# A change to a kernel

A Trainium2 kernel in raw Bass. Each change is traced through the code before it is run; then its result is given, and at the end why.

## The inputs

From the reference program:

~~~python
kernel_name = 'mk_gnn_preln_d4_gnn_r32_810ac8'
~~~

The reference program's inputs, by name, type and shape:

~~~text
x: float32 [3125, 64]
src: int32 [103125]
dst: int32 [103125]
edge_attr_64: float32 [103125, 64]
edge_attr_8: float32 [103125, 8]
edge_weight: float32 [103125]
L0_gnn_W: float32 [64, 64]
L0_gnn_a: float32 [1, 128]
L0_gnn_ln_gamma: float32 [64]
L0_gnn_ln_beta: float32 [64]
L1_gnn_Wk1: float32 [64, 64]
L1_gnn_Wk2: float32 [64, 64]
L1_gnn_Wk3: float32 [64, 576]
L1_gnn_Wv1: float32 [64, 64]
L1_gnn_Wv2: float32 [64, 64]
L1_gnn_Wv3: float32 [64, 576]
L1_gnn_W_logit: float32 [128, 4]
L1_gnn_W_out: float32 [576, 64]
L2_gnn_W: float32 [64, 64]
L2_gnn_a_src: float32 [64]
L2_gnn_a_dst: float32 [64]
L2_gnn_b: float32 [64]
L3_gnn_attn_w: float32 [128]
~~~

## The kernel

This version passes the check below. Parts that the changes do not touch are left out, as marked.

~~~python
from contextlib import ExitStack, contextmanager
import concourse.bass as bass
from concourse import mybir
P = 128
N, D, E = 3125, 64, 103125
NB = -(-N // P)
NP = NB * P
W = 808
K = 4
T = W // K
TW = K * P
S = 8
# ... lines 13 to 15 left out
COLS = 512
NJ = -(-N // COLS)
CROW = 3126
CSIZE = P * NB * CROW
DUMP = NP * N + 1
BEFORE = 2048.0
BIG = 1.0e30
EPS = 1e-5
HEADS = ((0, 10), (10, 28), (28, 46), (46, 64))
# ... lines 25 to 31 stand in the diff
    def ran(self, ins):
        ins.then_inc(self.sem, 1)
        self.n += 1
    def settle(self):
        if self.var is None:
            if self.n:
                self.eng.wait_ge(self.sem, self.n)
        else:
            self.eng.wait_ge(self.sem, self.var + self.n)
    def do(self, ins):
        self.ran(ins)
        self.settle()
    @contextmanager
    def loop(self, trips, steps):
        n = self.n
        with self.eng.Fori(0, trips) as i:
            self.var = i * steps
            yield i
            assert self.n - n == steps, (self.n - n, steps)
        self.var, self.n = None, n + trips * steps
def build(nc, x_in, src_in, dst_in, dst_before, dst_after, ea64, ea8, ew, w0, a0, gam, bet, wk1, wk2, wk3, wv1, wv2, wv3,
          wlog, wout, w2, a2s, a2d, b2, aw3, const, pair_weights, out):
    F32, BF16, I32 = mybir.dt.float32, mybir.dt.bfloat16, mybir.dt.int32
    ALU, ACT, AX = mybir.AluOpType, mybir.ActivationFunctionType, mybir.AxisListType.X
    c_flat = nc.dram_tensor("c_flat", (CSIZE, 1), F32).ap()
    c_zero_v = c_flat.rearrange("(p b f) o -> p b (f o)", p=P, b=NB)
    c_rows = c_flat[0:NP * N, :].rearrange("(b p f) o -> b p (f o)", b=NB, p=P)
# ... lines 59 to 70 stand in the diff
        def sem(name):
            return ctx.enter_context(nc.semaphore(name))
        cst = sb("cst", [P, C_ALL])
        ident = cst[:, C_ID:C_ID + P]
        dump = cst[:, C_DUMP:C_DUMP + KG]
        nid = cst[:, C_NID:C_NID + NB]
# ... lines 77 to 82 left out
        srci = sb("srci", [P, W], I32)
        dsti = sb("dsti", [P, W], I32)
        same_prev = sb("same_prev", [P, W])
        same_next = sb("same_next", [P, W])
# ... lines 87 to 92 stand in the diff
        vrep = sb("vrep", [D, 3, P])
        stat = sb("stat", [P, 4, NB])
        gamb = sb("gamb", [P, D])
# ... lines 96 to 103 left out
        cnt, cnt_in, row_f = (sb(n, [P, NB])[:, :] for n in ("cnt", "cnt_in", "row_f"))
# ... lines 105 to 125 left out
        zeros = cb(CROW)
# ... lines 127 to 151 left out
        agg = sb("agg", [P, NB, D + 1])
        idle = [m_row[:, i * (GW // 2):(i + 1) * (GW // 2)] for i in range(6)]
        idle += [agg[:, :, :].rearrange("p b f -> p (b f)")[:, i * (GW // 2):(i + 1) * (GW // 2)] for i in range(2)]
# ... lines 155 to 166 stand in the diff
            c.at = stage_at
            return c
        cs = stage()
        raw, square = cs(W * S), cs(W * S)
        parts = [[cs(W * S, BF16) for _ in range(3)], [cs(W * S, BF16) for _ in range(2)]]
# ... lines 172 to 181 stand in the diff
        bt = [cw(TW) for _ in range(4)]
# ... lines 183 to 191 stand in the diff
        fwd = [cm(W) for _ in range(4)]
        seg = cm(4 * W).rearrange("p (c h) -> p c h", h=4)
        c3 = stage()
        xs2 = [c3(K * D) for _ in range(2)]
        hv = [c3(TW) for _ in range(2)]
        xa = [c3(K * 2 * D) for _ in range(2)]
# ... lines 198 to 204 left out
        run = [c3(K * D) for _ in range(2)]
        got = c3(NB * D).rearrange("p (b f) -> p b f", b=NB)
        nfull = sb("nfull", [P, 2])
        repl = sb("repl", [P, D])
        gate_f, gate_b = sb("gate_f", [D, P]), sb("gate_b", [D, P])
        gate_m, gate_c = sb("gate_m", [4, P]), sb("gate_c", [4, P])
# ... lines 211 to 223 stand in the diff
        row_counted = sem("row_counted")
        rows_ready = sem("rows_ready")
        ln_var, ln_std, h_ready = sem("ln_var"), sem("ln_std"), sem("h_ready")
        ht_ps, ht_sb = sem("ht_ps"), sem("ht_sb")
        proj_ps, proj_sb, brow_ps, brow_sb = sem("proj_ps"), sem("proj_sb"), sem("brow_ps"), sem("brow_sb")
# ... lines 229 to 240 left out
        act_q, act_a = sem("act_q"), sem("act_a")
        table_out = sem("table_out")
        ea_in = [sem(f"ea_in{i}") for i in range(2)]
# ... lines 244 to 251 stand in the diff
            sem("h1_ps"), sem("h1_sb"), sem("h2k_ps"), sem("h2v_ps"), sem("h2k_sb"), sem("h2v_sb"))
        tb_ps, bt_sb, yk_ps, prod_sb, lg_ps, lg_sb = (
            sem("tb_ps"), sem("bt_sb"), sem("yk_ps"), sem("prod_sb"), sem("lg_ps"), sem("lg_sb"))
# ... lines 255 to 285 left out
        def _(sp):
            sp.dma_start(cst[:, :], const).then_inc(consts, 16)
            sp.dma_start(srci[:, :], src_in).then_inc(loaded, 16)
            sp.dma_start(dsti[:, :], dst_in).then_inc(loaded, 16)
# ... lines 290 to 295 left out
            sp.dma_start(wtmp[:, 0, :], w0).then_inc(wloaded, 16)
# ... lines 297 to 324 left out
            def load_pass(rows, tiles, arrived, used, base):
                n = len(tiles)
                def one(b, r, quarter=None, half=None):
# ... lines 328 to 331 left out
                    sp.dma_start(tiles[r % n], rows[bass.ds(b, 1), :, :].rearrange("o p f -> (o p) f")).then_inc(arrived[r % n], 16)
# ... lines 333 to 335 left out
            def load4(b, r):
                sp.dma_start(ctile4[r % 4], c_rows[bass.ds(b, 1), :, :].rearrange("o p f -> (o p) f")).then_inc(c4_in[r % 4], 16)
            def store_mask(b, r):
# ... lines 339 to 341 left out
                sp.dma_start(mask_rows[bass.ds(b, 1), :, :].rearrange("o p f -> (o p) f"), mask[r % 2]).then_inc(mask_out[r % 2], 16)
# ... lines 343 to 360 left out
            sp.dma_start(h_table[0:NP, :].rearrange("(b p) f -> p b f", p=P), h[:, :, :]).then_inc(table_out, 16)
# ... lines 362 to 365 left out
            sp.wait_ge(table_out, 32)
            sp.wait_ge(split_out, 16 * 6)
            barrier(sp, 3)
# ... lines 369 to 381 stand in the diff
            for s_ in range(S):
# ... lines 383 to 424 stand in the diff
            barrier(sp, 4)
            sp.dma_start(wedge, ew).then_inc(split_in, 16)
            barrier(sp, 5)
            sp.wait_ge(setup_p, 2)
            def p2_rows(t, par):
                sp.dma_start(xs2[par], xs_dump[:, bass.ds(t * (K * D), K * D)]).then_inc(tile_in[par], 16)
            def p2_hidden(t, par):
                for k in range(2):
                    sp.dma_start(hv[par][k * D:(k + 1) * D, :], hs_dump[bass.ds(t, 1), :, :].rearrange("o p f -> (o p) f")).then_inc(hidden_in[par], 16)
                    sp.dma_start(sht2[par][32 * k:32 * k + 3 * S, :], sh_rows[1, :, bass.ds(t * TW, TW)]).then_inc(hidden_in[par], 16)
            def p2_store(t, par):
                sp.wait_ge(run_sb, t + 1)
                sp.dma_start(run_v[:, bass.ds(t * (K * D), K * D)], run[par]).then_inc(run_out[par], 16)
# ... lines 438 to 472 left out
        def _(pool):
            pool.wait_ge(rows_ready, 1)
            for b in range(NB):
                if b >= 4:
                    pool.wait_ge(row_counted, b - 3)
                pool.indirect_dma_start(out=found[b % 4], out_offset=None, in_=dst_in,
                                        in_offset=bass.IndirectOffsetOnAxis(ap=row_i[:, b:b + 1], axis=0)).then_inc(row_found[b % 4], 16)
            pool.wait_ge(c_zeroed, 16 * NB)
            def scatter(g, par):
# ... lines 482 to 484 left out
                for k in range(KG):
                    pool.indirect_dma_start(out=c_flat, out_offset=bass.IndirectOffsetOnAxis(ap=cidx[par][:, k:k + 1], axis=0),
                                            in_=count[par][:, k:k + 1], in_offset=None,
                                            compute_op=ALU.add, oob_is_err=True).then_inc(scattered, 16)
                pool.wait_ge(scattered, (g + 1) * (16 * KG))
            with pool.Fori(0, (G - 1) // 2) as i:
                scatter(i * 2, 0)
                scatter(i * 2 + 1, 1)
# ... lines 493 to 500 stand in the diff
                if n is not None:
                    pool.wait_ge(xs_out[par], n * 16)
                    pool.wait_ge(u_ready, t - 1)
# ... lines 504 to 512 stand in the diff
            with pool.Fori(0, (T - 2) // 2) as i:
                for r in range(2):
# ... lines 515 to 520 left out
            def p2_xa(t, par, n):
# ... lines 522 to 531 left out
                pool.tensor_tensor(x0[par].rearrange("p (c f) -> p c f", c=K), i0[:, :, 0, :], ac[:, :, 0:1].to_broadcast([P, K, D]), ALU.mult).then_inc(xa_sb, 1)
# ... lines 533 to 539 left out
            pool.indirect_dma_start(out=run_rows, out_offset=bass.IndirectOffsetOnAxis(ap=first_end[:, 0:1], axis=0),
                                    in_=carryc[:, :], in_offset=None, compute_op=ALU.add, oob_is_err=True).then_inc(carry_out, 16)
            pool.wait_ge(carry_out, 16)
            for b in range(NB):
                pool.indirect_dma_start(out=got[:, b, :], out_offset=None, in_=run_rows,
                                        in_offset=bass.IndirectOffsetOnAxis(ap=end_i[:, b:b + 1], axis=0)).then_inc(sums_in, 16)
# ... lines 546 to 549 left out
        def _(pe):
# ... lines 551 to 553 left out
            pe.wait_ge(wloaded, 16 * 11)
            for k in range(2):
                last = pe.transpose(ps[1 + k][0:D, 0:D], wtmp[:, k, :], ident[0:D, 0:D])
            last.then_inc(setup_a, 1)
# ... lines 558 to 561 left out
            def node_stage(k, layer):
                pe.wait_ge(h_ready, layer + 1)
                for b in range(NB):
                    last = pe.transpose(ps[b // 4][0:D, (b % 4) * P:(b % 4 + 1) * P], h[:, b, :], ident)
                    if b % 4 == 3 or b == NB - 1:
                        last.then_inc(ht_ps, 1)
                pe.wait_ge(ht_sb, NJ * (k + 1))
                for b in range(NB):
                    last = pe.matmul(ps[b // 7][:, (b % 7) * (D + 2):(b % 7 + 1) * (D + 2)], ht[:, b * P:(b + 1) * P], main[:, k, :],
                                     start=True, stop=True)
                    if b % 7 == 6 or b == NB - 1:
                        last.then_inc(proj_ps, 1)
                for j in range(NJ):
                    if j == 4:
                        pe.wait_ge(proj_sb, 4 * (k + 1))
                    n = min(COLS, NP - j * COLS)
                    pe.matmul(ps[(4 + j) % 8][:, 0:n], vrep[:, k, :], ht[:, j * COLS:j * COLS + n], start=True, stop=True).then_inc(brow_ps, 1)
            def sums(base, rows):
                def body(b, par, i):
# ... lines 581 to 583 left out
                    for j in range(NJ):
                        n = min(COLS, N - j * COLS)
                        last = pe.matmul(ps[j][0:rows, 0:n], lw[par][:, 0:rows], ptile[par][:, j * COLS:j * COLS + n],
                                         start=isinstance(b, int) and b == 0, stop=isinstance(b, int) and b == NB - 1)
                    last.then_inc(pv_done, 1)
# ... lines 589 to 594 left out
            def back(k, rows):
                pe.wait_ge(ot_sb, NJ * (k + 1))
                pe.wait_ge(ot_clear, k + 1)
                for b in range(NB):
                    last = pe.transpose(ps[b // 7][:, (b % 7) * rows:(b % 7 + 1) * rows], ot[0:rows, b * P:(b + 1) * P], ident[0:rows, 0:rows])
# ... lines 600 to 605 stand in the diff
            barrier(pe, 2)
            barrier(pe, 3)
            pe.wait_ge(weights_in, 1)
            def p1(t, par, front, heavy, late, n, m=None):
                q = 1 - par
                wait = lambda s_, v: at(s_, v, pe)
                def guard():
                    if not isinstance(t, int):
                        fence(pe, pe_go)
                def tb(j):
                    wait(bt_sb, (t - 1) * 4 + j - 1)
                    if j == 0:
                        pe.wait_ge(sht_in[q], m * 32)
                    guard()
                    rows = slice(32 * (j % 2), 32 * (j % 2 + 1))
                    pe.matmul(ps[5 + j % 2][:, :], sel[rows, j, :], sht[q][rows, :], start=True, stop=True).then_inc(tb_ps, 1)
# ... lines 622 to 686 stand in the diff
            p1(3, 1, True, True, True, 2, 2)
            with pe.Fori(0, (T - 4) // 2) as i:
                for r in range(2):
                    p1(i * 2 + (4 + r), r, True, True, True, i + 3, i + (2 + r))
            p1(T, 0, False, True, True, None, T // 2)
            p1(T + 1, 1, False, False, True, None)
            barrier(pe, 4)
            def flip(n, out_rows, src, cols):
                pe.wait_ge(chain_d, n)
                pe.transpose(out_rows, src, ident[0:cols, 0:cols]).then_inc(chain_p, 1)
            flip(1, ps[0][0:4, 0:P], repl[:, 0:4], P)
            flip(2, ps[1][0:4, 0:P], repl[:, 4:8], P)
            for k in range(4):
                flip(3 + 2 * k, ps[2][0:4, 0:P], tail4[:, :], P)
                lo = 0 if k % 2 == 0 else 1
                flip(4 + 2 * k, ps[3][:, 0:4], chainr[0:4, lo:lo + P], 4)
            barrier(pe, 5)
            def p2(t, par, front, heavy, late, n=None):
                q = 1 - par
                wait = lambda s_, v: at(s_, v, pe)
                def guard():
                    if not isinstance(t, int):
                        fence(pe, pe_go)
                def tb(j, tile, v):
                    rows = slice(32 * (j % 2), 32 * (j % 2 + 1))
                    pe.matmul(ps[3 + j % 2][:, :], sel[rows, j, :], v[rows, :], start=True, stop=True).then_inc(tv_ps, 1)
                def y(j):
                    rows = slice(j % 2 * D, (j % 2 + 1) * D)
                    if j < 4:
                        last = pe.matmul(ps[5 + j % 2][:, :], v3[j][rows, :], hv[q][rows, :], start=True, stop=True)
                    else:
                        for half in range(2):
                            last = pe.matmul(ps[1][half * D:(half + 1) * D, 0:TW // 2], v3[4][rows, 0:D],
                                             hv[q][rows, half * (TW // 2):(half + 1) * (TW // 2)], start=True, stop=True)
                    last.then_inc(y_ps, 1)
                def om(j):
                    for k in range(2):
                        if j < 4:
                            last = pe.matmul(ps[2][k * D:(k + 1) * D, 0:TW // 2], wo[j], vt[j][:, k * (TW // 2):(k + 1) * (TW // 2)], start=j == 0, stop=False)
                        else:
                            last = pe.matmul(ps[2][k * D:(k + 1) * D, 0:TW // 2], wo[4 + k], vt[4], start=False, stop=True)
# ... lines 728 to 739 left out
                if front:
# ... lines 741 to 745 left out
                    for c in range(K):
                        last = pe.transpose(ps[0][:, c * P:(c + 1) * P], xa[par][:, ORDER[c] * P:(ORDER[c] + 1) * P], ident)
# ... lines 748 to 753 left out
                if late:
# ... lines 755 to 757 left out
                    for g in range(2):
                        last = pe.transpose(ps[7][:, g * P:(g + 1) * P], msgt[:, g * P:(g + 1) * P], ident)
# ... lines 760 to 792 left out
            for k, layer in enumerate((2, 3)):
                node_stage(1 + k, layer)
                pe.wait_ge(maxed, NB * (k + 1))
                for b in range(NB):
                    last = pe.transpose(ps[b // 4][:, (b % 4) * P:(b % 4 + 1) * P], big_m[:, b * P:(b + 1) * P], ident)
                    if b % 4 == 3 or b == NB - 1:
                        last.then_inc(mt_ps, 1)
                pe.wait_ge(mt_sb, NJ * (k + 1))
                for j in range(NJ):
                    n = min(COLS, NP - j * COLS)
                    pe.wait_ge(diag_sb, NJ * k + j + 1)
                    pe.matmul(ps[j][:, 0:n], ones[:, :], m_row[:, j * COLS:j * COLS + n], start=True, stop=True).then_inc(mrow_ps, 1)
# ... lines 805 to 809 left out
        def _(act):
# ... lines 811 to 813 left out
            def node_stage(k):
                for j in range(NJ):
                    n = min(COLS, NP - j * COLS)
                    act.wait_ge(ht_ps, NJ * k + j + 1)
                    act.activation(ht[:, j * COLS:j * COLS + n], ps[j][0:D, 0:n], ACT.Copy).then_inc(ht_sb, 1)
                for j in range(NJ):
                    n = min(COLS, NP - j * COLS)
                    act.wait_ge(brow_ps, NJ * k + j + 1)
                    act.activation(brow[:, j * COLS:j * COLS + n], ps[(4 + j) % 8][:, 0:n], ACT.Copy).then_inc(brow_sb, 1)
            def evac(k, rows):
                act.wait_ge(pv_done, NB * (k + 1))
# ... lines 825 to 832 stand in the diff
                if not (isinstance(b, int) and b < 2):
                    act.wait_ge(row_maxed, b - 1)
# ... lines 835 to 866 left out
            def keep_logits(t):
                at(lg_ps, t - 1, act)
# ... lines 869 to 885 stand in the diff
                wait(h2v_ps, t + 1)
                if n is not None:
                    act.wait_ge(hs_out[par], n)
                act.activation(h2v[par][0:D, :], ps[4][0:D, :], ACT.Gelu_apprx_tanh).then_inc(h2v_sb, 1)
            p1(0, 0, None, late=False)
            p1(1, 1, None, late=False)
# ... lines 892 to 904 left out
            def p2(t, par, front, late):
                wait = lambda s_, v: at(s_, v, act)
                if late:
                    wait(msg_ps, t - 1)
                    wait(msgx_ps, t - 2)
                    act.activation(msgt, ps[2][:, 0:TW // 2], ACT.Copy).then_inc(msg_sb, 1)
                if front:
                    wait(xa_ps, t + 1)
                    wait(dt_sb, (t - 1) * 4)
                    act.activation(xat[par], ps[0][:, :], ACT.Copy).then_inc(xat_sb, 1)
                    wait(vt_sb, (t - 1) * 5)
                    act.activation(x0t[par], ps[1][:, 0:TW // 2], ACT.Copy).then_inc(xat_sb, 1)
# ... lines 917 to 957 left out
        def _(dve):
            st = Steps(dve, dve_steps)
            do, ran, settle = st.do, st.ran, st.settle
            V = nc.vector
            def signal(s_):
                dve.drain().then_inc(s_, 1)
# ... lines 964 to 1015 left out
            def norm(src, dest, n, relu=0):
# ... lines 1017 to 1020 left out
                V.tensor_reduce(out=stat[:, 2, :], in_=tmp_n[:, :, :], op=ALU.add, axis=AX).then_inc(ln_var, 1)
# ... lines 1022 to 1027 left out
            def node_stage(k, layer):
                norm(x[:, :, :], h[:, :, :], (1, 3, 4, 5)[layer], layer + 1)
                for g in range(4):
                    n = min(7, NB - 7 * g)
                    dve.wait_ge(proj_ps, 4 * k + g + 1)
                    V.tensor_copy(out=proj[:, 7 * g:7 * g + n, :], in_=ps[g][:, 0:n * (D + 2)].rearrange("p (b f) -> p b f", b=n)).then_inc(proj_sb, 1)
                dve.wait_ge(proj_sb, 4 * (k + 1))
                dve.wait_ge(brow_sb, NJ * (k + 1))
            node_stage(0, 0)
            for b in range(NB):
                dve.wait_ge(row_found[b % 4], 16 * (b // 4 + 1))
                ran(V.scalar_tensor_tensor(junk_w, found[b % 4], nid[:, b:b + 1], ones_w, ALU.is_le, ALU.mult, accum_out=cnt_in[:, b:b + 1]))
                settle()
                V.scalar_tensor_tensor(junk_w, found[b % 4], nid[:, b:b + 1], ones_w, ALU.is_equal, ALU.mult, accum_out=exist[:, b:b + 1]).then_inc(row_counted, 1)
# ... lines 1042 to 1049 stand in the diff
                    dve.wait_ge(scattered, (g - 1) * (16 * KG))
                p4 = pairs[:, bass.ds(g * KG, KG)]
                for k in range(KG):
                    ran(V.scalar_tensor_tensor(products[k], fb[par], pairs[:, bass.ds(g * KG + k, 1)], wj[:, k, :],
# ... lines 1054 to 1057 left out
                V.tensor_tensor(cidx[par], later, p4, ALU.add).then_inc(group_ready, 1)
# ... lines 1059 to 1084 left out
            def l0_mid(b, r):
                dve.wait_ge(scored, b + 1)
                V.scalar_tensor_tensor(stile[r % 2], brow[:, 0:N], mx[r][:, 1:2], stile[r % 2], ALU.add, ALU.max).then_inc(arg_ready, 1)
            def l0_back(b, r):
# ... lines 1089 to 1095 left out
                V.tensor_scalar(lw[par][:, 0:D], proj[:, bass.ds(b, 1), 0:D].rearrange("p b f -> p (b f)"), m[:, 2:3], None, ALU.mult).then_inc(p_ready, 1)
# ... lines 1097 to 1117 left out
            def clear_tail(k):
                dve.wait_ge(pv_done, NB * (k + 1))
                V.memset(ot[:, N:NP], 0.0).then_inc(ot_clear, 1)
# ... lines 1121 to 1130 left out
            def split_components():
                dve.wait_ge(split_in, 16)
                do(V.tensor_tensor(square, raw, raw, ALU.mult))
                for v, (high, mid, low) in zip((square, raw), parts):
                    V.tensor_copy(out=high, in_=v).then_inc(split_sb, 1)
                    dve.wait_ge(split_sb, 1 if v is square else 4)
                    do(V.tensor_tensor(v, v, high, ALU.subtract))
# ... lines 1138 to 1148 stand in the diff
                    ran(V.tensor_copy(out=k3[j][half * D:(half + 1) * D, :], in_=cols))
                    cols = wv3n[:, D:9 * D].rearrange("p (d s) -> p d s", s=S)[:, :, 2 * j + half]
                    ran(V.tensor_copy(out=v3[j][:, half * D:(half + 1) * D], in_=cols))
# ... lines 1152 to 1165 stand in the diff
                    wait(tb_ps, (t - 1) * 4 + j + 1)
# ... lines 1167 to 1199 stand in the diff
                exchange[0] += 1
                signal(chain_d)
# ... lines 1202 to 1253 left out
            def p2(t, par, heavy, late, n):
                q = 1 - par
                wait = lambda s_, v: at(s_, v, dve)
                def rows(j):
                    wait(tv_ps, (t - 1) * 4 + j + 1)
                    wait(xat_sb, t * 2)
                    wait(vt_sb, (t - 1) * 5 + j - 1)
                    V.tensor_tensor(dt_[j % 2], ps[3 + j % 2][:, :], xat[q], ALU.mult).then_inc(dt_sb, 1)
# ... lines 1262 to 1276 left out
                if late:
# ... lines 1278 to 1282 left out
                    for c in range(K):
                        before = run[par][:, (c - 1) * D:c * D] if c else run[q][:, (K - 1) * D:K * D]
                        step = V.scalar_tensor_tensor(run[par][:, c * D:(c + 1) * D], before, same_prev[:, bass.ds((t - 2) * K + c, 1)],
# ... lines 1286 to 1320 left out
            for k, layer in enumerate((2, 3)):
# ... lines 1322 to 1355 left out
                def rear(b, r, half):
# ... lines 1357 to 1361 left out
                    V.tensor_scalar(lw[par][:, 0:D], proj[:, bass.ds(b, 1), 0:D].rearrange("p b f -> p (b f)"), 1.0, None, ALU.mult).then_inc(p_ready, 1)
# ... lines 1363 to 1394 left out
def kernel(**inputs):
# ... lines 1396 to 1399 left out
    def rows(a, fill, shape):
        a = np.asarray(a)
        full = np.full((P * W,) + a.shape[1:], fill, a.dtype)
        full[:E] = a
        return full.reshape(shape)
    arrays = {k: np.asarray(v) for k, v in inputs.items()}
    src, dst = (rows(arrays[k], f, (P * W,)) for k, f in (("src", PAD_SRC), ("dst", PAD_DST)))
# ... lines 1407 to 1413 stand in the diff
    const = np.zeros((P, C_ALL), np.float32)
    p, n = np.arange(P)[:, None], np.arange(GW)[None, :]
    const[:, C_ID:C_ID + P] = np.eye(P)
    weights = np.empty((P, KG, GW), ml_dtypes.bfloat16)
    for k in range(KG):
        weights[:, k, :] = np.where(n < KG * p + k, BEFORE, 1.0)
        const[:, C_DUMP + k] = DUMP + k * P + np.arange(P)
    arrays["pair_weights"] = weights
    for part in range(3):
        for s in range(S):
# ... lines 1424 to 1429 stand in the diff
    for name in _INPUTS:
        a = np.ascontiguousarray(arrays[name])
        feed[f"in_{name}"] = a
        args.append(nc.dram_tensor(f"in_{name}", a.shape, mybir.dt.from_np(a.dtype), kind="ExternalInput").ap())
    out = nc.dram_tensor("out", (N, D), mybir.dt.float32, kind="ExternalOutput").ap()
    build(nc, *args, out)
    return run_bass_kernel_spmd(nc, [feed], core_ids=[0]).results[0]["out"]
~~~

## The check

Each version is built for the chip and then run in the instruction-level simulator with its race detector on. The run must end, and the outputs must be finite and agree with the reference within bounds. A version can fail by a data race, a semaphore race, a deadlock, NaN or inf, wrong values, a read of memory that it has not written, or a refusal by the build. The simulator fills memory that was never written with NaN and refuses most reads of bytes that still belong to an earlier tile.

## Change 1, to the kernel above

~~~diff
--- before.py
+++ after.py
@@ -25,7 +25,8 @@
 ORDER = (0, 2, 1, 3)
 HROWS = NP + P
 C_ID, C_DUMP, C_SEL, C_NID = 0, P, P + KG, P + KG + 4 * P
-C_ALL = C_NID + NB
+C_AFTER, C_WRAP = C_NID + NB, C_NID + NB + P
+C_ALL = C_WRAP + P
 class Steps:
     def __init__(self, eng, sem):
         self.eng, self.sem, self.n, self.var = eng, sem, 0, None
@@ -59,12 +60,13 @@
     mask_rows = nc.dram_tensor("mask_rows", (NB, P, N), BF16).ap()
     pair_rows = nc.dram_tensor("pair_rows", (G, GW), F32).ap()
     h_table = nc.dram_tensor("h_table", (HROWS, D), F32).ap()
+    placed = nc.dram_tensor("placed", (P * W + NP, D), F32).ap()
+    placed_v = placed[0:P * W, :].rearrange("(p c) f -> p (c f)", p=P)
     xs_dump = nc.dram_tensor("xs_dump", (P, W * D), F32).ap()
     sh_rows = nc.dram_tensor("sh_rows", (2, 3 * S, P * W), BF16).ap()
     hs_dump = nc.dram_tensor("hs_dump", (T, D, TW), F32).ap()
     run_rows = nc.dram_tensor("run_rows", (P * W, D), F32).ap()
     run_v = run_rows.rearrange("(p c) f -> p (c f)", p=P)
-    ea64_v = ea64.rearrange("p c f -> p (c f)")
     with ExitStack() as ctx:
         def sb(name, shape, dt=F32):
             return ctx.enter_context(nc.sbuf_tensor(name, shape, dt))
@@ -87,6 +89,9 @@
         exist = sb("exist", [P, NB])
         first_end = sb("first_end", [P, 1], I32)
         end_i = sb("end_i", [P, NB], I32)
+        start_i = sb("start_i", [P, NB], I32)
+        upto = sb("upto", [P, NB + 1])
+        seed = sb("seed", [P, D])
         row_i = sb("row_i", [P, NB], I32)
         proj = sb("proj", [P, NB, D + 2])
         main = sb("main", [D, 3, D + 2])
@@ -155,12 +160,11 @@
         products = [v.bitcast(BF16) for v in idle]
         c1 = Carve()
         logit = c1(W * 4).rearrange("p (c h) -> p c h", h=4)
-        w1 = [c1(P) for _ in range(2)]
-        w2kk, w2v = c1(P), c1(D)
+        w1, wb = c1(P), c1(P)
         k3 = [c1(D) for _ in range(5)]
         v3 = [c1(P) for _ in range(5)]
         wo = [c1(D) for _ in range(6)]
-        wl = c1(4)
+        wl = c1(16).rearrange("p (o n) -> p o n", o=2)
         stage_at = c1.at
         def stage():
             c = Carve()
@@ -172,10 +176,9 @@
         parts[1].append(square[:, 0:W * S // 2].bitcast(BF16))
         cw = stage()
         wk3n, wv3n = cw(9 * D), cw(9 * D)
-        ea = [cw(K * D) for _ in range(2)]
-        eat = [cw(2 * P) for _ in range(2)]
+        eat = [cw(TW // 2) for _ in range(2)]
         sht = [cw(TW, BF16) for _ in range(2)]
-        ut = [cw(TW) for _ in range(2)]
+        ut = [cw(TW // 2) for _ in range(2)]
         h1 = cw(TW)
         h2k = [cw(TW) for _ in range(2)]
         h2v = [cw(TW) for _ in range(2)]
@@ -183,9 +186,9 @@
         prod = [cw(TW) for _ in range(2)]
         xs = [cw(K * D) for _ in range(2)]
         xd = [cw(K * D) for _ in range(2)]
-        u = [cw(K * 2 * D) for _ in range(2)]
-        gidx_all = sb("gidx_all", [P, T, 2 * K], I32)
-        gidx = [sb(f"gidx{i}", [P, 2 * K], I32) for i in range(2)]
+        first = [cw(K * D) for _ in range(2)]
+        u = [cw(K * D) for _ in range(2)]
+        gidx = [sb(f"gidx{i}", [P, K], I32) for i in range(2)]
         cm = stage()
         wedge, gate, last_of = cm(W), cm(W), cm(W)
         scan = cm(W)
@@ -211,13 +214,17 @@
         chainr = sb("chainr", [D, P + 1])
         tail4, carry4 = sb("tail4", [P, 4]), sb("carry4", [P, 4])
         carryc = sb("carryc", [P, D])
-        ps = [ctx.enter_context(nc.psum_tensor(f"ps{i}", [P, COLS], F32)) for i in range(8)]
+        banks = ctx.enter_context(nc.psum_tensor("banks", [P, 8 * COLS], F32))
+        ps = [banks[:, i * COLS:(i + 1) * COLS] for i in range(8)]
         phase = sem("phase")
         pe_go, pool_go, dve_go = sem("pe_go"), sem("pool_go"), sem("dve_go")
         dve_steps = sem("dve_steps")
         loaded, wloaded, consts = sem("loaded"), sem("wloaded"), sem("consts")
         setup_d, setup_p, setup_a = sem("setup_d"), sem("setup_p"), sem("setup_a")
         c_zeroed, pairs_out = sem("c_zeroed"), sem("pairs_out")
+        placed_zeroed, placed_out, seed_in = sem("placed_zeroed"), sem("placed_out"), sem("seed_in")
+        counted, shifted = sem("counted"), sem("shifted")
+        first_in = [sem(f"first_in{i}") for i in range(2)]
         fb_in = [sem(f"fb_in{i}") for i in range(2)]
         group_ready, scattered = sem("group_ready"), sem("scattered")
         row_found = [sem(f"row_found{i}") for i in range(4)]
@@ -244,8 +251,7 @@
         gathered = [sem(f"gathered{i}") for i in range(2)]
         xs_out = [sem(f"xs_out{i}") for i in range(2)]
         hs_out = [sem(f"hs_out{i}") for i in range(2)]
-        tr_ps, eat_sb, u_ready, ut_ps, ut_sb = (
-            sem("tr_ps"), sem("eat_sb"), sem("u_ready"), sem("ut_ps"), sem("ut_sb"))
+        u_ready, ut_ps, ut_sb = sem("u_ready"), sem("ut_ps"), sem("ut_sb")
         idx_ready = sem("idx_ready")
         sht_in = [sem(f"sht_in{i}") for i in range(2)]
         h1_ps, h1_sb, h2k_ps, h2v_ps, h2k_sb, h2v_sb = (
@@ -369,13 +375,14 @@
             sp.wait_ge(setup_p, 1)
             for k in range(2):
                 r = slice(k * D, (k + 1) * D)
-                sp.dma_start(w1[k][r, 0:D], wk1).then_inc(wloaded, 16)
-                sp.dma_start(w1[k][r, D:P], wv1).then_inc(wloaded, 16)
-                sp.dma_start(w2kk[0:D, r], wk2).then_inc(wloaded, 16)
+                sp.dma_start(w1[r, 0:D], wk1).then_inc(wloaded, 16)
+                sp.dma_start(w1[r, D:P], wv1).then_inc(wloaded, 16)
+                sp.dma_start(wb[0:D, r], wk2).then_inc(wloaded, 16)
                 sp.dma_start(wk3n[r, :], wk3).then_inc(wloaded, 16)
                 sp.dma_start(wv3n[r, :], wv3).then_inc(wloaded, 16)
-            sp.dma_start(w2v[D:P, :], wv2).then_inc(wloaded, 16)
-            sp.dma_start(wl, wlog).then_inc(wloaded, 16)
+                sp.dma_start(wl[r, 0, 4 * k:4 * k + 4], wlog[D:2 * D, :]).then_inc(wloaded, 16)
+                sp.dma_start(wl[r, 1, 4 * k:4 * k + 4], wlog[0:D, :]).then_inc(wloaded, 16)
+            sp.dma_start(wb[D:P, 0:D], wv2).then_inc(wloaded, 16)
             for k in range(2):
                 sp.dma_start(wo[4 + k][k * D:(k + 1) * D, :], wout[0:D, :]).then_inc(wloaded, 16)
             wout_v = wout[D:D * 9, :].rearrange("(d s) o -> s d o", s=S)
@@ -383,42 +390,47 @@
                 half = s_ % 2
                 sp.dma_start(wo[s_ // 2][half * D:(half + 1) * D, :], wout_v[s_]).then_inc(wloaded, 16)
             def p1_load(t, par):
-                sp.dma_start(ea[par], ea64_v[:, bass.ds(t * (K * D), K * D)]).then_inc(ea_in[par], 16)
+                sp.dma_start(eat[par], ea64[bass.ds(t, 1), :, :].rearrange("o p f -> (o p) f")).then_inc(ea_in[par], 16)
+            def p1_first(t, par):
+                sp.dma_start(first[par], placed_v[:, bass.ds(t * (K * D), K * D)]).then_inc(first_in[par], 16)
             def p1_components(t, par):
                 for k in range(2):
                     sp.dma_start(sht[par][32 * k:32 * k + 3 * S, :], sh_rows[0, :, bass.ds(t * TW, TW)]).then_inc(sht_in[par], 16)
-            def p1_stores(t, par, xs_n, h2_n):
-                if xs_n is not None:
-                    sp.wait_ge(gathered[par], xs_n)
-                    sp.dma_start(xs_dump[:, bass.ds(t * (K * D), K * D)], xs[par]).then_inc(xs_out[par], 16)
-                if h2_n is not None:
-                    sp.wait_ge(h2v_sb, t)
-                    sp.dma_start(hs_dump[bass.ds(t - 1, 1), :, :].rearrange("o d n -> (o d) n"), h2v[1 - par][0:D, :]).then_inc(hs_out[1 - par], 16)
-            full = 2 * K * 16
-            p1_load(0, 0)
-            p1_load(1, 1)
-            p1_components(0, 0)
-            p1_components(1, 1)
-            p1_stores(0, 0, full, None)
-            sp.wait_ge(tr_ps, 1)
+            def p1_rows(t, par, n):
+                sp.wait_ge(gathered[par], n)
+                sp.dma_start(xs_dump[:, bass.ds(t * (K * D), K * D)], xs[par]).then_inc(xs_out[par], 16)
+            def p1_value(t, par):
+                sp.wait_ge(h2v_sb, t + 1)
+                sp.dma_start(hs_dump[bass.ds(t, 1), :, :].rearrange("o d n -> (o d) n"), h2v[par][0:D, :]).then_inc(hs_out[par], 16)
+            full = K * 16
+            def p1_turn(t, par, n, more=2):
+                p1_rows(t, par, n)
+                if more > 1:
+                    sp.wait_ge(u_ready, t + 1)
+                    p1_first(t + 2, par)
+                if more:
+                    sp.wait_ge(h1_ps, t)
+                    p1_load(t + 1, 1 - par)
+                sp.wait_ge(tb_ps, t * 4 - 4)
+                p1_components(t, par)
+                p1_value(t - 1, 1 - par)
+            for par in range(2):
+                p1_load(par, par)
+                p1_first(par, par)
+                p1_components(par, par)
+            for par in range(2):
+                p1_rows(par, par, full)
+                sp.wait_ge(u_ready, par + 1)
+                p1_first(par + 2, par)
+            sp.wait_ge(h1_ps, 1)
             p1_load(2, 0)
-            p1_stores(1, 1, full, 1)
+            p1_value(0, 0)
             with sp.Fori(0, (T - 4) // 2) as i:
                 for r in range(2):
-                    sp.wait_ge(tr_ps, i * 2 + (2 + r))
-                    p1_load(i * 2 + (3 + r), 1 - r)
-                    sp.wait_ge(tb_ps, i * 8 + (4 + 4 * r))
-                    p1_components(i * 2 + (2 + r), r)
-                    p1_stores(i * 2 + (2 + r), r, i * full + 2 * full, 1)
-            sp.wait_ge(tr_ps, T - 2)
-            p1_load(T - 1, 1)
-            sp.wait_ge(tb_ps, 4 * (T - 3))
-            p1_components(T - 2, 0)
-            p1_stores(T - 2, 0, (T // 2) * full, 1)
-            sp.wait_ge(tb_ps, 4 * (T - 2))
-            p1_components(T - 1, 1)
-            p1_stores(T - 1, 1, (T // 2) * full, 1)
-            p1_stores(T, 0, None, 1)
+                    p1_turn(i * 2 + (2 + r), r, i * full + 2 * full)
+            p1_turn(T - 2, 0, (T // 2) * full, 1)
+            p1_turn(T - 1, 1, (T // 2) * full, 0)
+            p1_value(T - 1, 1)
             for par in range(2):
                 sp.wait_ge(xs_out[par], 16 * (T // 2))
                 sp.wait_ge(hs_out[par], 16 * (T // 2))
@@ -493,8 +505,14 @@
             scatter(G - 1, 0)
             barrier(pool, 1)
             barrier(pool, 2)
+            for b in range(NB):
+                pool.indirect_dma_start(out=placed, out_offset=bass.IndirectOffsetOnAxis(ap=start_i[:, b:b + 1], axis=0),
+                                        in_=h[:, b, :], in_offset=None).then_inc(placed_out, 16)
+            pool.wait_ge(placed_out, 16 * NB)
             barrier(pool, 3)
-            for v in (w1[0], w1[1], w2kk, w2v, k3[4], wo[4], wo[5], sht[0], sht[1]):
+            pool.indirect_dma_start(out=seed[:, :], out_offset=None, in_=h_table,
+                                    in_offset=bass.IndirectOffsetOnAxis(ap=dsti[:, 0:1], axis=0)).then_inc(seed_in, 16)
+            for v in (wb, wl, k3[4], wo[4], wo[5], sht[0], sht[1]):
                 z = pool.memset(v, 0.0)
             z.then_inc(setup_p, 1)
             def p1_gather(t, par, n):
@@ -504,9 +522,8 @@
                 pool.wait_ge(idx_ready, t + 1)
                 if not isinstance(t, int):
                     fence(pool, pool_go)
-                for k in range(2 * K):
-                    to = (xs, xd)[k // K][par]
-                    pool.indirect_dma_start(out=to[:, (k % K) * D:(k % K + 1) * D], out_offset=None, in_=h_table,
+                for k in range(K):
+                    pool.indirect_dma_start(out=xs[par][:, k * D:(k + 1) * D], out_offset=None, in_=h_table,
                                             in_offset=bass.IndirectOffsetOnAxis(ap=gidx[par][:, k:k + 1], axis=0)).then_inc(gathered[par], 16)
             p1_gather(0, 0, None)
             p1_gather(1, 1, None)
@@ -600,6 +617,10 @@
                     if b % 7 == 6 or b == NB - 1:
                         last.then_inc(agg_ps, 1)
             node_stage(0, 0)
+            pe.wait_ge(proj_sb, 4)
+            pe.wait_ge(counted, 1)
+            pe.matmul(ps[3][:, 0:NB], cst[:, C_AFTER:C_AFTER + P], upto[:, 1:NB + 1], start=True, stop=False)
+            pe.matmul(ps[3][:, 0:NB], cst[:, C_WRAP:C_WRAP + P], upto[:, 0:NB], start=False, stop=True).then_inc(shifted, 1)
             barrier(pe, 1)
             sums(0, D)
             back(0, D)
@@ -622,65 +643,59 @@
                 def kmm(j):
                     wait(bt_sb, (t - 1) * 4 + j + 1)
                     guard()
-                    last = pe.matmul(ps[7][D:P, :], k3[j], bt[j], start=j == 0, stop=j == 3)
+                    for k in range(2):
+                        last = pe.matmul(ps[7][k * D:(k + 1) * D, 0:TW // 2], k3[j], bt[j][:, k * (TW // 2):(k + 1) * (TW // 2)], start=j == 0, stop=j == 3)
                     if j == 3:
                         last.then_inc(yk_ps, 1)
                 if heavy:
                     tb(0)
                     tb(1)
+                if front:
+                    pe.wait_ge(ea_in[par], n * 16)
+                    wait(h1_sb, t)
+                    guard()
+                    for k in range(2):
+                        last = pe.matmul(ps[1 + k][:, 0:TW // 2], w1[k * D:(k + 1) * D, :], eat[par][k * D:(k + 1) * D, :], start=True, stop=True)
+                    last.then_inc(h1_ps, 1)
                 if late:
                     wait(prod_sb, t - 1)
                     wait(lg_sb, t - 2)
-                    wait(eat_sb, min(t, T) if isinstance(t, int) else t)
-                    guard()
-                    for c in range(K):
-                        last = pe.matmul(ps[0][:, 256 + ORDER[c] * 4:256 + (ORDER[c] + 1) * 4], prod[par][:, c * P:(c + 1) * P], wl, start=True, stop=True)
+                    wait(ut_sb, min(t, T) if isinstance(t, int) else t)
+                    guard()
+                    for g in range(2):
+                        for o in range(2):
+                            last = pe.matmul(ps[0][:, 256 + g * 8:256 + (g + 1) * 8], prod[par][:, o * (TW // 2) + g * P:o * (TW // 2) + (g + 1) * P], wl[:, o, :],
+                                             start=o == 0, stop=o == 1)
                     last.then_inc(lg_ps, 1)
-                if front:
-                    pe.wait_ge(ea_in[par], n * 16)
-                    wait(eat_sb, t)
-                    wait(lg_sb, t - 2)
-                    guard()
-                    for g in range(2):
-                        last = pe.transpose(ps[0][:, g * P:(g + 1) * P], ea[par][:, g * P:(g + 1) * P], ident)
-                    last.then_inc(tr_ps, 1)
                 if heavy:
+                    tb(2)
+                    tb(3)
                     wait(prod_sb, t - 1)
                     wait(h2k_sb, t)
                     guard()
-                    pe.matmul(ps[7][0:D, :], k3[4], h2k[q], start=True, stop=True)
-                    kmm(0)
-                    tb(2)
-                if front:
-                    wait(eat_sb, t + 1)
-                    wait(h1_sb, t)
-                    guard()
-                    for g in range(2):
-                        last = pe.matmul(ps[2][:, g * 256:(g + 1) * 256], w1[g], eat[par], start=True, stop=True)
-                    last.then_inc(h1_ps, 1)
-                if heavy:
-                    kmm(1)
-                    tb(3)
+                    for k in range(2):
+                        pe.matmul(ps[7][k * D:(k + 1) * D, TW // 2:TW], k3[4][0:D, :], h2k[q][0:D, k * (TW // 2):(k + 1) * (TW // 2)], start=True, stop=True)
                 if front:
                     wait(u_ready, t + 1)
                     wait(ut_sb, t)
-                    guard()
-                    for c in range(K):
-                        last = pe.transpose(ps[1][:, c * P:(c + 1) * P], u[par][:, ORDER[c] * P:(ORDER[c] + 1) * P], ident)
+                    wait(lg_sb, t - 1)
+                    guard()
+                    for g in range(2):
+                        last = pe.transpose(ps[0][:, g * P:(g + 1) * P], u[par][:, g * P:(g + 1) * P], ident)
                     last.then_inc(ut_ps, 1)
                 if heavy:
-                    kmm(2)
+                    kmm(0)
+                    kmm(1)
                 if front:
                     wait(h1_sb, t + 1)
                     wait(h2k_sb, t)
-                    guard()
-                    pe.matmul(ps[3][:, :], w2kk, h1, start=True, stop=True).then_inc(h2k_ps, 1)
+                    wait(h2v_sb, t)
+                    guard()
+                    pe.matmul(ps[3][:, :], wb[0:D, :], h1[0:D, :], start=True, stop=True).then_inc(h2k_ps, 1)
+                    pe.matmul(ps[4][0:D, :], wb[D:P, 0:D], h1[D:P, :], start=True, stop=True).then_inc(h2v_ps, 1)
                 if heavy:
+                    kmm(2)
                     kmm(3)
-                if front:
-                    wait(h2v_sb, t)
-                    guard()
-                    pe.matmul(ps[4][0:D, :], w2v, h1, start=True, stop=True).then_inc(h2v_ps, 1)
             p1(0, 0, True, False, False, 1)
             p1(1, 1, True, True, False, 1, 1)
             p1(2, 0, True, True, True, 2, 1)
@@ -825,8 +840,13 @@
                 for j in range(NJ):
                     n = min(COLS, N - j * COLS)
                     act.activation(ot[0:rows, j * COLS:j * COLS + n], ps[j][0:rows, 0:n], ACT.Copy).then_inc(ot_sb, 1)
+            act.wait_ge(c_zeroed, 16 * NB)
+            step = W * D // 22
+            for k in range(22):
+                act.dma_start(placed_v[:, k * step:min((k + 1) * step, W * D)], zeros[:, 0:step]).then_inc(placed_zeroed, 16)
             deviation(1)
             node_stage(0)
+            act.wait_ge(placed_zeroed, 16 * 22)
             barrier(act, 1)
             def l0_mask(b, r, quarter, half):
                 act.wait_ge(c4_in[r], quarter * 16 + 16)
@@ -869,17 +889,15 @@
                 act.activation(logit[:, bass.ds((t - 2) * K, K), :], ps[0][:, 256:256 + 4 * K].rearrange("p (c h) -> p c h", h=4), ACT.Copy).then_inc(lg_sb, 1)
             def p1(t, par, n, late=True):
                 wait = lambda s_, v: at(s_, v, act)
-                wait(tr_ps, t + 1)
-                wait(h1_ps, t - 1)
-                act.activation(eat[par], ps[0][:, 0:256], ACT.Copy).then_inc(eat_sb, 1)
+                wait(h1_ps, t + 1)
+                wait(h2v_ps, t)
+                act.activation(h1.rearrange("p (k n) -> p k n", k=2), banks[:, COLS:3 * COLS].rearrange("p (k n) -> p k n", k=2)[:, :, 0:TW // 2],
+                               ACT.Gelu_apprx_tanh).then_inc(h1_sb, 1)
                 if late:
                     keep_logits(t)
-                wait(h1_ps, t + 1)
-                wait(h2v_ps, t)
-                act.activation(h1, ps[2][:, :], ACT.Gelu_apprx_tanh).then_inc(h1_sb, 1)
                 wait(ut_ps, t + 1)
                 wait(prod_sb, t - 1)
-                act.activation(ut[par], ps[1][:, :], ACT.Copy).then_inc(ut_sb, 1)
+                act.activation(ut[par], ps[0][:, 0:TW // 2], ACT.Copy).then_inc(ut_sb, 1)
                 wait(h2k_ps, t + 1)
                 wait(yk_ps, t - 1)
                 act.activation(h2k[par], ps[3][:, :], ACT.Gelu_apprx_tanh).then_inc(h2k_sb, 1)
@@ -1042,8 +1060,17 @@
                 dve.wait_ge(row_counted, b + 1)
             ran(V.tensor_scalar(exist[:, :], exist[:, :], 1.0, None, ALU.min))
             do(V.scalar_tensor_tensor(cnt, row_f, float(W), cnt_in, ALU.mult, ALU.add))
+            ran(V.memset(upto[:, 0:1], 0.0))
+            ran(V.tensor_copy(out=upto[:, 1:NB + 1], in_=cnt))
+            signal(counted)
             do(V.tensor_scalar(cnt, cnt, -1.0, 0.0, ALU.add, ALU.max))
             do(V.tensor_copy(out=end_i[:, :], in_=cnt))
+            ran(V.tensor_scalar(row_f, exist[:, :], -1.0, 1.0, ALU.mult, ALU.add))
+            dve.wait_ge(shifted, 1)
+            do(V.tensor_tensor(cnt_in, ps[3][:, 0:NB], exist[:, :], ALU.mult))
+            do(V.scalar_tensor_tensor(cnt, nid, float(P * W), row_f, ALU.add, ALU.mult))
+            do(V.tensor_tensor(cnt, cnt, cnt_in, ALU.add))
+            do(V.tensor_copy(out=start_i[:, :], in_=cnt))
             def group(g, par, n):
                 dve.wait_ge(fb_in[par], n * 16)
                 if not (isinstance(g, int) and g < 2):
@@ -1138,11 +1165,9 @@
                     V.tensor_copy(out=mid, in_=v).then_inc(split_sb, 1)
                     dve.wait_ge(split_sb, 2 if v is square else 5)
                     V.tensor_tensor(low, v, mid, ALU.subtract).then_inc(split_sb, 1)
-            for k, v in enumerate((srci, dsti)):
-                ran(V.tensor_copy(out=gidx_all[:, :, k * K:(k + 1) * K], in_=v[:, :].rearrange("p (t k) -> p t k", k=K)))
             split_components()
             barrier(dve, 3)
-            dve.wait_ge(wloaded, 16 * (11 + 22))
+            dve.wait_ge(wloaded, 16 * (11 + 25))
             for j in range(4):
                 for half in range(2):
                     cols = wk3n[half * D:(half + 1) * D, D:9 * D].rearrange("p (d s) -> p d s", s=S)[:, :, 2 * j + half]
@@ -1152,14 +1177,22 @@
             ran(V.tensor_copy(out=k3[4][0:D, :], in_=wk3n[0:D, 0:D]))
             ran(V.tensor_copy(out=v3[4][:, 0:D], in_=wv3n[:, 0:D]))
             signal(weights_in)
+            def fill(t, par, c):
+                if c == 0:
+                    before, keep = (seed[:, :], None) if isinstance(t, int) and t == 0 else (xd[1 - par][:, (K - 1) * D:K * D], 0)
+                    if keep is None:
+                        return V.tensor_copy(out=xd[par][:, 0:D], in_=before)
+                else:
+                    before = xd[par][:, (c - 1) * D:c * D]
+                return V.scalar_tensor_tensor(xd[par][:, c * D:(c + 1) * D], before, same_prev[:, bass.ds(t * K + c, 1)],
+                                              first[par][:, c * D:(c + 1) * D], ALU.mult, ALU.add)
             def both(t, par, n):
                 dve.wait_ge(gathered[par], n)
                 at(ut_ps, t - 1, dve)
-                a, b_ = (v[par].rearrange("p (c o f) -> p c o f", c=K, o=1).to_broadcast([P, K, 2, D]) for v in (xs, xd))
-                V.tensor_tensor(u[par].rearrange("p (c o f) -> p c o f", c=K, o=2), a, b_, ALU.mult).then_inc(u_ready, 1)
+                V.tensor_tensor(u[par], xs[par], xd[par], ALU.mult).then_inc(u_ready, 1)
             def indices(t, par):
-                V.tensor_copy(out=gidx[par][:, :], in_=gidx_all[:, bass.ds(t, 1), :].rearrange("p t k -> p (t k)")).then_inc(idx_ready, 1)
-            def p1(t, par, n=None):
+                V.tensor_copy(out=gidx[par][:, :], in_=srci[:, bass.ds(t * K, K)]).then_inc(idx_ready, 1)
+            def p1(t, par, n=None, f=None, late=True, heavy=True):
                 q = 1 - par
                 wait = lambda s_, v: at(s_, v, dve)
                 def times(j):
@@ -1167,33 +1200,48 @@
                     wait(h2k_sb, t)
                     wait(yk_ps, t - 1)
                     V.tensor_tensor(bt[j], ps[5 + j % 2][:, :], h2k[q], ALU.mult).then_inc(bt_sb, 1)
-                times(0)
-                if n is not None and not (isinstance(t, int) and t > T - 3):
-                    indices(t + 2, par)
-                times(1)
-                times(2)
-                times(3)
-                wait(yk_ps, t)
-                wait(ut_sb, t)
-                wait(lg_ps, t - 2)
-                V.tensor_tensor(prod[q], ps[7][:, :], ut[q], ALU.mult).then_inc(prod_sb, 1)
+                if late:
+                    wait(yk_ps, t - 1)
+                    wait(ut_sb, t - 1)
+                    wait(lg_ps, t - 3)
+                    V.tensor_tensor(prod[par].rearrange("p (o n) -> p o n", o=2), ps[7].rearrange("p (o n) -> p o n", o=2),
+                                    ut[par].rearrange("p (o n) -> p o n", o=1).to_broadcast([P, 2, TW // 2]), ALU.mult).then_inc(prod_sb, 1)
+                if heavy:
+                    times(0)
+                    times(1)
                 if n is not None:
+                    dve.wait_ge(first_in[q], f)
+                    ran(fill(t + 1, q, 0))
+                if heavy:
+                    times(2)
+                if n is not None:
+                    settle()
+                    ran(fill(t + 1, q, 1))
+                if heavy:
+                    times(3)
+                if n is not None:
+                    settle()
+                    do(fill(t + 1, q, 2))
+                    do(fill(t + 1, q, 3))
                     both(t + 1, q, n)
-            full = 2 * K * 16
-            indices(0, 0)
-            indices(1, 1)
-            both(0, 0, full)
-            indices(2, 0)
-            both(1, 1, full)
-            p1(1, 1, 2 * full)
-            p1(2, 0, 2 * full)
-            p1(3, 1, 3 * full)
-            with dve.Fori(0, (T - 6) // 2) as i:
-                p1(i * 2 + 4, 0, i * full + 3 * full)
-                p1(i * 2 + 5, 1, i * full + 4 * full)
-            p1(T - 2, 0, T // 2 * full)
+                    if not (isinstance(t, int) and t > T - 4):
+                        indices(t + 3, q)
+            full = K * 16
+            for t in range(2):
+                indices(t, t)
+            dve.wait_ge(seed_in, 16)
+            p1(-1, 1, full, 16, late=False, heavy=False)
+            p1(0, 0, full, 16, late=False, heavy=False)
+            p1(1, 1, 2 * full, 32, late=False)
+            p1(2, 0, 2 * full, 32)
+            with st.loop((T - 6) // 2, 8) as i:
+                for r in range(2):
+                    p1(i * 2 + (3 + r), 1 - r, i * full + 3 * full, i * 16 + 48)
+            for t in range(T - 3, T - 1):
+                p1(t, t % 2, (t + 1) // 2 * full + full, (t + 1) // 2 * 16 + 16)
             p1(T - 1, 1)
             p1(T, 0)
+            p1(T + 1, 1, heavy=False)
             barrier(dve, 4)
             exchange = [0]
             def flipped():
@@ -1407,7 +1455,8 @@
     arrays["src"], arrays["dst"] = src.reshape(P, W), dst.reshape(P, W)
     arrays["dst_before"] = np.concatenate([np.full(1, -1, dst.dtype), dst[:-1]]).reshape(P, W)
     arrays["dst_after"] = np.concatenate([dst[1:], np.full(1, -1, dst.dtype)]).reshape(P, W)
-    arrays["edge_attr_64"] = rows(arrays["edge_attr_64"], 0, (P, W, D))
+    ea64 = rows(arrays["edge_attr_64"], 0, (P, T, K, D))[:, :, list(ORDER), :].reshape(P, T, 2, 2, D)
+    arrays["edge_attr_64"] = ea64.transpose(1, 2, 4, 3, 0).reshape(T, P, TW // 2)
     ea8 = rows(arrays["edge_attr_8"], 0, (P, T, K, S))[:, :, list(ORDER), :]
     arrays["edge_attr_8"] = ea8.transpose(3, 1, 2, 0).reshape(P, W * S)
     arrays["edge_weight"] = rows(arrays["edge_weight"], 0, (P, W))
@@ -1424,6 +1473,8 @@
             for at_ in (0, 32):
                 const[at_ + part * S + s, C_SEL + (s // 2) * P + (s % 2) * D:C_SEL + (s // 2) * P + (s % 2 + 1) * D] = 1.0
     const[:, C_NID:C_NID + NB] = p + P * np.arange(NB)[None, :]
+    const[:, C_AFTER:C_AFTER + P] = np.eye(P, k=1)
+    const[P - 1, C_WRAP] = 1.0
     arrays["const"] = const
     nc = bacc.Bacc("TRN2", target_bir_lowering=False, num_devices=1)
     feed, args = {}, []
~~~

### Trace

1. The diff, in order.
- Constants: `C_AFTER`, `C_WRAP` add 256 columns to `cst`.
- DRAM: `placed` with P*W+NP rows, viewed as `placed_v`; `ea64_v` goes.
- SBUF: `start_i`, `upto`, `seed` are new; `gidx_all` goes, and `gidx` has K columns.
- Carves: `w1`, `wb`, `wl` of 16; `eat`, `ut`, `u` of 256; `first` is new, `ea` goes.
- PSUM: one tensor `banks`, with `ps` as slices.
- SP: new weight loads, `p1_first`, `p1_turn`. Pool: scatter to `placed`, gather of `seed`, K gathers per tile.
- PE: shift matmuls in ps[3], a new p1 order over ps[0..4] and ps[7]. ACT: 22 zeroing DMAs, h1 from two banks.
- DVE: starts, `fill`, `prod` one turn later, `st.loop(..., 8)`. Host: `ea64` transposed.

2. Space. `gidx_all` freed 202*8*4 = 6464 bytes per partition. The additions are 1024 (`cst`) + 100 + 104 + 256. The work stage falls by 1024 words (ea -512, ut -512, u -512, first +512), and c1 also shrinks. No growth arises.

3. Weight count. Per k there are 7 loads, so 14; then `wb[D:P, 0:D]` 1, `wo[4 + k]` 2, and S = 8, for 25. `wait_ge(wloaded, 16 * (11 + 25))` agrees. `w1` is no longer zeroed, but its four quarters are all loaded. `wl` and `wb` are zeroed before `setup_p`, and the loads follow that wait.

4. Are the starts right? `np.eye(P, k=1)` gives out[p,b] = upto[p-1,b+1] = cnt of node 128b+p-1. `const[P - 1, C_WRAP]` gives out[0,b] = upto[127,b], which is 0 at b=0. The result is the count of edges below the node. Absent nodes go to 103424+nid, at most 106623, and `placed` has 106624 rows. Indices are unique, as a scatter needs.

5. Bank ps[3] for the shift: `proj_sb` 4 says that the fourth projection has been evacuated, and brow uses banks 4..7, 0, 1, 2. DVE waits `shifted` before reading, and the drain in `signal(counted)` orders `upto`. No conflict.

6. Column layout. A half k holds positions 2k and 2k+1, which under ORDER (0,2,1,3) are c = k and k+2. Block g of `prod`, column 4k+h, lands at 256+(2g+k)*4+h, so c = 2g+k. The transposes of `u` put c=2g+k at rows kD and column block g. The host order (t,k,d,g,p) matches. `wl[:,0]` takes wlog[D:2D] for the bt half and `wl[:,1]` the h2k half. All agree.

7. Written-bits in ps[7]. The Trainium skill's PSUM page states that a first matmul clears bits over the whole bank on the quadrants it writes. `k3[4]` finishes in columns 256:512 before kmm(0) starts, and no start falls between kmm(0) and kmm(3). In ps[0] each g pair closes before the next start. Data in the other columns survives.

8. Do PE and ACT meet in ps[0]? At turn t the logit matmuls wait `ut_sb` t and `lg_sb` t-2; the transposes wait `lg_sb` t-1, meaning this turn's logits were copied. ACT reads `ut` after `ut_ps` t+1. For ps[1], ps[2], `h1_sb` t guards. The two w1 row tiles write different banks, and likewise the wb pair.

9. DVE turns. At t=-1: fill(0) with first_in[0] 16, both(0), indices(2). At t=1: tile 2, 32. The loop begins at t=3 (tile 4, 48) and ends at t=198 (tile 199), 98 trips. Each trip has 2*4 = 8 counted steps. At t=199, tile 200 waits (100+1)*16. `fill` reads its predecessor only after `settle`. `xd[q]` is rewritten at turn t after `h2k_sb` t, which lies behind the transposes of tile t-1, hence behind its reader (at t=1 through times(0)).

10. SP turns. `p1_first(t+2)` follows `u_ready` t+1, so `first[par]` is free. At t=2 it waits 3, which needs tile 2's `first`, already loaded in the prologue. `p1_load(t+1)` follows `h1_ps` t, and components wait 4t-4, the end of tile t-2. The last turn, t=201, loads neither. No cycle is found.

11. Who writes every byte of `placed_v` before `p1_first`? The fill scheme needs 0 wherever no run starts: `before * same_prev + first`. Zeroing is
`step = W * D // 22`
`placed_v[:, k * step:min((k + 1) * step, W * D)]`.
W*D = 808*64 = 51712, and 51712 // 22 = 2350. k=0 covers 0:2350, k=10 covers 23500:25850, and k=21 covers 49350:min(51700, 51712) = 51700. The `min` never bites. Columns 51700:51712 stay unwritten in every partition.

12. Could the scatter cover them? Those 12 floats are features 52..63 of edge column 807. A scatter row covers them only where a node's run starts exactly at edge p*808+807. At most 3200 node rows are shared over 103424 edge slots, so nearly all partitions miss it. The printed code has no other writer of `placed`. `placed_zeroed` counts 22 DMAs and is satisfied regardless.

13. The reader: SP's `p1_turn(199, ...)`, the last loop trip (i=98, r=1), issues `p1_first(201, 1)`, reading columns 201*256 = 51456 to 51712. That includes the 12 unwritten ones. Then `fill(201, 1, 3)` adds them into `xd[1]`, giving NaN even with `same_prev` 1, since an addition keeps NaN. `u`, `ut`, `prod` and the logits of tile 201 inherit it.

14. Left-out lines: whether `h` is final at barrier 2 and what PAD_DST is are not visible. Neither changes step 11.

15. Ranking. Ordering, counts, layouts and space hold where printed. The short zeroing is certain on every schedule: 12 floats per partition of `placed` are read without having been written, first by the load of tile 201, and NaN in the logits follows. The forecast is a read of never-written memory, with NaN as the other face of the same fault.

Verdict before the run: it reads memory that it has not written, or goes out of bounds (chance of passing: 6 in 100).

### Result

The version produced NaN or inf.

~~~text
NonfiniteError: placed has 1500 nan elements, 4.57763671875%
~~~

## Trying a fix

Steps 11 to 13 found it. The message's 4.57763671875% makes 1500 of 32768 elements, the 128 by 256 load of tile 201 from `placed`; 1500 is 12 columns in 125 partitions. A repair must carry the zeroing to column 51712, with source widths to match.

~~~diff
--- before.py
+++ after.py
@@ -842,7 +842,7 @@
                     act.activation(ot[0:rows, j * COLS:j * COLS + n], ps[j][0:rows, 0:n], ACT.Copy).then_inc(ot_sb, 1)
             act.wait_ge(c_zeroed, 16 * NB)
-            step = W * D // 22
+            step = -(-W * D // 22)
             for k in range(22):
-                act.dma_start(placed_v[:, k * step:min((k + 1) * step, W * D)], zeros[:, 0:step]).then_inc(placed_zeroed, 16)
+                act.dma_start(placed_v[:, k * step:min((k + 1) * step, W * D)], zeros[:, 0:min(step, W * D - k * step)]).then_inc(placed_zeroed, 16)
             deviation(1)
             node_stage(0)
~~~

`step` becomes 2351. Slices k=0 to 20 reach column 49371, and k=21 fills 49371:51712 with 2341 source columns, so both sides match. 2351 stays below `CROW` at 3126, and 22 DMAs still give 16 * 22. No space is added. The remaining risk is a fault that the early stop hid: the logit path, the last turns of `p1`, or an unprinted line. The printed counts and orders of those hold, which makes a pass likely. Chance of passing: 84 in 100.

The patched version passed the check.

The run confirms that the short zeroing was the fault and that nothing behind it fails the check; the patched version was not run on a chip. The patch cures the fault and gives up no overlap and no part of the change. The two changed lines, in one hunk, were run together, so neither is proven alone. Another place to mend is the piece count: 32 divides 51712 into pieces of 1616, with `16 * 22` in the wait changed to match.

## Why change 1 failed

The deciding rule is that the simulator fills unwritten memory with NaN, together with the code's arithmetic. Before the change the destination features needed no zeroed buffer: `xd` was gathered row by row from `h_table`. A chip would be harmed too: apart from the scatter rows that trace step 12 allows for, nothing printed writes those HBM bytes, and `fill` adds them to the destination features of real edges, so the result would depend on leftover data.

The trace in hindsight. The forecast was right, and steps 11 to 13 decided it. The elements short of 128*12 = 1536 bear out step 12, which allowed for scatter rows covering a few partitions. The report is of NaN found in `placed` itself, ahead of the `fill` arithmetic that step 13 follows. Step 8 misnames one operand: after `ut_ps` t+1 ACT reads `ps[0]` and writes `ut`; its conclusion about the bank is not affected. The patched version leaves the start indices, turn counts, `ps[7]` grouping and `st.loop` untouched, and its pass found no fault there in the simulator. Step 14 left the left-out `h` and PAD_DST lines open, and the verdict did not rest on them.

To carry over. When a change clears a buffer in a fixed number of equal pieces, multiply the floored piece size by the count and compare it with the full extent; a `min` caps an overrun but never fills a shortfall, and the semaphore count is met either way.
